# A change to a kernel

A Trainium2 kernel in raw Bass. Each change is traced through the code before it is run; then its result is given, and at the end why.

## The inputs

From the reference program:

~~~python
kernel_name = 'mk_metaformer_d2_conv_nhwc256_r4_8f92ba'
~~~

The reference program's inputs, by name, type and shape:

~~~text
x: float32 [4, 16, 16, 64]
L0_conv_Wq: float32 [64, 64]
L0_conv_Wk: float32 [64, 64]
L0_conv_Wv: float32 [64, 64]
L0_conv_w_lr: float32 [64]
L0_conv_w_forget: float32 [64]
L0_conv_w_eta: float32 [64]
L0_conv_w1_0: float32 [64, 128]
L0_conv_w2_0: float32 [128, 64]
L0_conv_w1_1: float32 [64, 128]
L0_conv_w2_1: float32 [128, 64]
L0_ffn_Wr: float32 [64, 8]
L0_ffn_br: float32 [8]
L0_ffn_ln_g: float32 [8, 64]
L0_ffn_ln_b: float32 [8, 64]
L0_ffn_W1: float32 [8, 64, 256]
L0_ffn_b1: float32 [8, 256]
L0_ffn_W2: float32 [8, 256, 64]
L0_ffn_b2: float32 [8, 64]
L1_conv_w1: float32 [1, 1, 64, 16]
L1_conv_b1: float32 [1, 1, 1, 16]
L1_conv_w2: float32 [3, 3, 64, 16]
L1_conv_b2: float32 [1, 1, 1, 16]
L1_conv_w3: float32 [1, 1, 64, 1]
L1_conv_b3: float32 [1, 1, 1, 1]
L1_ffn_U_i: float32 [64, 64]
L1_ffn_V_i: float32 [64, 64]
L1_ffn_b_i: float32 [64]
L1_ffn_U_f: float32 [64, 64]
L1_ffn_V_f: float32 [64, 64]
L1_ffn_b_f: float32 [64]
L1_ffn_U_c: float32 [64, 64]
L1_ffn_V_c: float32 [64, 64]
L1_ffn_b_c: float32 [64]
L1_ffn_U_o: float32 [64, 64]
L1_ffn_V_o: float32 [64, 64]
L1_ffn_b_o: float32 [64]
~~~

## The kernel

This version passes the check below. Parts that the changes do not touch are left out, as marked.

~~~python
from contextlib import ExitStack
import concourse.bass as bass
from concourse import mybir
import numpy as np
F32 = mybir.dt.float32
ALU = mybir.AluOpType
ACT = mybir.ActivationFunctionType
AX = mybir.AxisListType.X
B, T, C, D = 4, 16, 16, 64
DE = 128
NTOK = B * T * C
NT = NTOK // 128
E, H, HC = 8, 256, 2
W = 16
S = W * W
PADW = W + 2
KAPPA = 0.044715
RT2PI = float(np.sqrt(2.0 / np.pi))
CH = 16
FILL, FILL_N = 3, 512
# ... lines 21 to 29 stand in the diff
PAIRS = (0, 2, 1, 3)
KROW = tuple((LO, HI)[k] for k in KIND)
HROW = tuple((HI, LO)[k] for k in KIND)
COL20 = tuple((slice(DE, DE + D), slice(DE + D, 2 * DE))[k] for k in KIND)
COL21 = tuple((slice(DE + D, 2 * DE), slice(DE, DE + D))[k] for k in KIND)
def wide(ap, n):
    return bass.AP(ap.tensor, ap.offset, [*ap.ap, [0, n]])
def mid(ap, n):
    return bass.AP(ap.tensor, ap.offset, [ap.ap[0], [0, n], *ap.ap[1:]])
def mid2(ap, n):
    return bass.AP(ap.tensor, ap.offset, [*ap.ap[:-1], [0, n], ap.ap[-1]])
def build(nc, i_, out):
    with ExitStack() as ctx:
        def sb(name, shape):
            return ctx.enter_context(nc.sbuf_tensor(name, shape, F32))
        names = {}
        def sem(name):
            if name not in names:
                names[name] = ctx.enter_context(nc.semaphore(name))
# ... lines 49 to 55 stand in the diff
        wr = sb("wr", [128, E])
        br = sb("br", [128, E])
        lng = sb("lng", [128, E])
# ... lines 59 to 84 left out
        xnT = sb("xnT", [128, NTOK])
        th = sb("th", [128, NT, 3])
        logit = sb("logit", [128, NT, 3])
        thx = sb("thx", [128, NT, 3, 8])
        ones = sb("ones", [128, 128])
# ... lines 90 to 93 left out
        QV = sb("QV", [128, NT, 2 * D])
        kk = sb("kk", [128, T, B, 32])
        hT = sb("hT", [128, E, HC, NTOK // 2])
        kf, vn, gram = (hT[:, n, :, :].rearrange("p a c -> p (a c)") for n in range(3))
        kf, vn = (v.rearrange("p (t b c) -> p t b c", t=T, b=B) for v in (kf, vn))
        gram = gram.rearrange("p (t d) -> p t d", t=T)
        qq = sb("qq", [128, NTOK])
# ... lines 101 to 103 left out
        WB = B * 2 * DE
        P = part(0, B, 2 * DE)
        E_ = part(WB, B, 2 * DE)
        Bn = part(2 * WB, B, 2 * DE)
        Pf = part(3 * WB, B, 2 * DE)
        Q = part(4 * WB, B, 2 * DE)
        w2T = sb("w2T", [128, B, DE])
        w1T = sb("w1T", [128, B, D])
        g0T, r0T, g1T, da1T, h1z, dz, dh1z = (sb(n, [128, B, 32]) for n in ("g0T", "r0T", "g1T", "da1T", "h1z", "dz", "dh1z"))
# ... lines 113 to 119 stand in the diff
        a_one = sb("a_one", [1, 2])
        FZ = sb("FZ", [128, 2 * DE])
        FS = sb("FS", [128, 2, DE])
        FW1 = sb("FW1", [128, 2 * DE])
# ... lines 124 to 130 stand in the diff
        XT = KK
        x2A = sb("x2A", [128, NTOK])
        t1T = sb("t1T", [128, NTOK])
# ... lines 134 to 148 left out
        halves = QV[:, :, :].rearrange("p n c -> p (n c)")
# ... lines 150 to 176 left out
        def _(sp):
            sp.dma_start(xs[:, :, :], i_["x"]).then_inc(sem("ld_x"), 16)
            for dst, key, s in ((ident[:, :], "ident", "ld_id"), (wqkv[:, :], "wqkv", "ld_a"),
                                (gmask[:, :, :], "gmask", "ld_g"), (goff[:, :], "goff", "ld_g"), (memw[:, :, :], "memw", "ld_m"),
# ... lines 181 to 192 left out
        def _(pool):
            nc.gpsimd.memset(warm[:, :], 0.0).then_inc(sem("warm"), 1)
            nc.gpsimd.memset(idle[:, :], 0.0)
            nc.gpsimd.memset(xnT[:, :], 0.0).then_inc(sem("idle"), 1)
# ... lines 197 to 202 stand in the diff
            nc.gpsimd.memset(gx[:, :, :, 0], 0.0)
            nc.gpsimd.memset(gx[:, :, :, 1], 1.0)
            nc.gpsimd.memset(gx[:, 0, :, 3], 1.0)
            nc.gpsimd.memset(gx[:, 1, :, 3], 0.0).then_inc(sem("gx_init"), 1)
            for t in (*img, *zim):
                nc.gpsimd.memset(t[:, :, :], 0.0)
            nc.gpsimd.memset(qq[:, :], 0.0).then_inc(sem("cleared"), 1)
# ... lines 210 to 232 stand in the diff
            nc.gpsimd.tensor_tensor(w1g[:, :, :], w1[:, :, :], wide(lng[:, :], 128), ALU.mult).then_inc(sem("w1g"), 1)
            pool.wait_ge(sem("f_y"), 2)
            nc.gpsimd.memset(W3, 0.0).then_inc(sem("zeros3"), 1)
            nc.gpsimd.memset(hist[:, :, :], 0.0).then_inc(sem("h_zeros"), 1)
        @block.tensor
        def _(pe):
            def busy(count, bank):
                for _ in range(count):
                    nc.tensor.matmul(bk[:, bank, 0:512], idle[:, 0:128], idle[:, 128:128 + 512], start=True, stop=True)
            def gap(place, bank, first):
                for _ in range(GAP[place]):
                    nc.tensor.matmul(bk[:, bank, first:512], idle[:, 0:128], idle[:, 128:128 + 512 - first], start=True, stop=True)
            pe.wait_ge(sem("idle"), 1)
            busy(AFTER[2], 7)
            pe.wait_ge(sem("ld_id"), 16)
            pe.wait_ge(sem("ln"), 1)
            for n in range(NT):
                ins = nc.tensor.transpose(bk[0:D, n // 4, (n % 4) * 128:(n % 4 + 1) * 128], xn[:, n, :], ident[:, :])
                if n % 4 == 3:
                    ins.then_inc(sem("xnT_ps"), 1)
            busy(AFTER[4], 7)
            pe.wait_ge(sem("ld_a"), 16)
            for n in range(NT):
# ... lines 256 to 270 stand in the diff
            pe.wait_ge(sem("kk_v"), 1)
            def a0_products(w, k, first):
                for b in PAIRS:
                    c = (b % 2) * C
                    for e in (LO, HI):
                        ins = nc.tensor.matmul(bk[e, KIND[b], c:c + C], w[KROW[b], b, e], k[KROW[b], b, 0:C],
# ... lines 277 to 293 stand in the diff
                    ins = nc.tensor.matmul(bk[32 * b:32 * b + C, 6 + t // 8, c:c + C], kk[LO, t, b, 0:C], kk[LO, t + 1, b, 0:C],
                                           start=True, stop=True, skip_group_check=True)
            ins.then_inc(sem("gram_ps"), 1)
            pe.wait_ge(sem("gates"), 1)
            busy(1, 2)
            pe.wait_ge(sem("masks"), 1)
            def pair(k):
                return slice(2 * k * C, (2 * k + 2) * C)
            for t in range(T):
                n = t + 1
                for k, r in enumerate((HI, LO)):
                    nc.tensor.matmul(bk[r, 2, pair(k)], ident[r, r], kk[r, t, 2 * k:2 * k + 2, 0:C], start=True, stop=False, skip_group_check=True)
# ... lines 306 to 309 left out
                for b in PAIRS:
                    ins = nc.tensor.matmul(bk[HROW[b], 2, b * C:(b + 1) * C], P[:, b, COL20[b]], g0T[:, b, 0:C], start=False, stop=True,
                                           skip_group_check=True)
# ... lines 313 to 319 stand in the diff
                pe.wait_ge(sem("y0"), n)
                gap(1, 0, 128)
                if t:
                    pe.wait_ge(sem("p1_new"), t)
                pe.wait_ge(sem("h1z"), n)
                for b in PAIRS:
                    c = 32 + (b % 2) * C
# ... lines 327 to 340 stand in the diff
                                           skip_group_check=True)
                ins.then_inc(sem("pred_ps"), 1)
                pe.wait_ge(sem("w2T"), n)
                for b in range(B):
                    ins = nc.tensor.transpose(bk[:, 3, b * DE:(b + 1) * DE], P[:, b, 0:DE], ident[:, :])
                ins.then_inc(sem("w1T_ps"), 1)
                pe.wait_ge(sem("dz"), n)
                for b in PAIRS:
                    c = 64 + (b % 2) * C
# ... lines 350 to 356 stand in the diff
                    ins = nc.tensor.transpose(bk[:, 6, 256 + k * DE:256 + (k + 1) * DE],
                                              tile[:, :, :].rearrange("p b c -> p (b c)"), ident[:, :])
                ins.then_inc(sem("toks_ps"), 1)
                pe.wait_ge(sem("da1T"), n)
                pe.wait_ge(sem("w1T"), n)
                for b in PAIRS:
                    ins = nc.tensor.matmul(bk[KROW[b], 2, 64 + b * C:64 + (b + 1) * C], w1T[:, b, :], da1T[:, b, 0:C],
# ... lines 364 to 371 stand in the diff
                for b in range(B):
                    nc.tensor.matmul(bk[32 * b:32 * b + C, 2, 128:128 + DE], dh1z[:, b, 0:C], w2T[:, b, :], start=True, stop=True)
                nc.tensor.transpose(bk[:, 2, 256:256 + DE], dh1z[:, :, :].rearrange("p b c -> p (b c)"), ident[:, :]).then_inc(sem("dg0_ps"), 1)
                pe.wait_ge(sem("toks"), n)
                if t:
                    pe.wait_ge(sem("E_new"), B * t)
# ... lines 378 to 389 stand in the diff
                    nc.tensor.matmul(bk[HROW[b], 4 + b, 0:DE], h1tok[r, HROW[b]], da1tok[r, :], start=True, stop=True)
                pe.wait_ge(sem("da0tok"), n)
                for b in range(B):
                    r = slice(32 * b, 32 * b + C)
                    nc.tensor.matmul(bk[KROW[b], 4 + b, 0:DE], ktok[r, :], da0tok[r, :], start=True, stop=True)
                pe.wait_ge(sem("dh1tok"), n)
                for b in range(B):
                    r = slice(32 * b, 32 * b + C)
# ... lines 398 to 403 stand in the diff
                                                   stop=True, skip_group_check=True)
                    ins.then_inc(sem("a0T"), 1)
            pe.wait_ge(sem("FZ"), 1)
            nc.tensor.matmul(bk[:, 0, 0:2 * DE], dup[:, :], FZ[:, :], start=True, stop=True).then_inc(sem("FW1_ps"), 1)
            busy(AFTER[0], 1)
            pe.wait_ge(sem("FW1"), 1)
            for n in range(2):
                nc.tensor.matmul(bk[:, 2 + n, :], FW1[:, 0:DE], qq[:, n * 512:(n + 1) * 512], start=True,
# ... lines 412 to 422 left out
            for n in range(NT):
# ... lines 424 to 427 left out
                ins = nc.tensor.matmul(bk[:, n // 4, (n % 4) * D:(n % 4 + 1) * D], h1F[:, n * 128:(n + 1) * 128], ident[:, 64:128],
# ... lines 429 to 434 left out
            for c in range(HC):
                nc.tensor.matmul(bk[:, 4 + c, 0:E], ident[:, :], b1[:, c, :], start=True, stop=False, skip_group_check=True)
            for e in range(E):
                for c in range(HC):
                    r = slice(c * D, (c + 1) * D)
                    ins = nc.tensor.matmul(bk[:, 4 + c, e:e + 1], w1[r, e, :], lnb[r, e:e + 1], start=False, stop=True,
                                           skip_group_check=True)
# ... lines 442 to 447 left out
            busy(AFTER[1], 7)
            pe.wait_ge(sem("XT"), 1)
            for n in range(NT):
                ins = nc.tensor.transpose(bk[:, 2 + n // 4, (n % 4) * 128:(n % 4 + 1) * 128], XT[:, n, :], ident[:, :])
# ... lines 452 to 460 left out
            def up_proj(g):
                if g % E == 0:
                    pe.wait_ge(sem("x2A"), 2 * (g // E + 1))
                for c in range(HC):
                    k = g * HC + c
                    r = slice(c * D, (c + 1) * D)
# ... lines 467 to 475 left out
            def down_proj(g):
                hf, e = g // E, g % E
                if e == 0:
                    nc.tensor.matmul(bk[0:D, 2 + hf, :], b2[:, :], W8T[:, hf * 512:(hf + 1) * 512], start=True, stop=False,
                                     skip_group_check=True)
                pe.wait_ge(sem("hw"), g + 1)
                for c in range(HC):
                    ins = nc.tensor.matmul(bk[c * D:(c + 1) * D, 2 + hf, :], w2[:, e, c, :], hT[:, e, c, :],
                                           start=(e == 0 and c == 1), stop=(e == E - 1), skip_group_check=True)
# ... lines 485 to 527 left out
            def taps(bank, kind, src, first, last):
                for k in range(9):
                    ins = nc.tensor.matmul(bk[:, bank, 0:S], cw[:, kind, k, :], src[:, k // 3:k // 3 + W, k % 3:k % 3 + W],
                                           start=(first and k == 0), stop=(last and k == 8), skip_group_check=True)
                return ins
            busy(AFTER[6], 0)
# ... lines 534 to 544 left out
            for g in range(2):
                pe.wait_ge(sem("rz"), g + 1)
                for c in range(2):
                    ins = nc.tensor.transpose(bk[:, 2 + g, c * 128:(c + 1) * 128], rz[g][:, c * 128:(c + 1) * 128], ident[:, :])
                ins.then_inc(sem("A3_ps"), 1)
            busy(AFTER[7], 0)
            pe.wait_ge(sem("ln"), 3)
            for c in range(2):
                for b in range(B):
                    ins = nc.tensor.transpose(bk[0:D, 4 + b // 2, (b % 2 * 2 + c) * 128:(b % 2 * 2 + c + 1) * 128], xn[:, 2 * b + c, :], ident[:, :])
            ins.then_inc(sem("t3T_ps"), 1)
            busy(AFTER[8], 7)
# ... lines 557 to 560 left out
            HALF = (slice(0, D), slice(D, 2 * D))
            def inputs_part(chunk, g):
                nc.tensor.matmul(bk[:, 3 * (chunk % 2) + g, 0:CH * B], lu[:, g, :], t3T[:, chunk * CH:(chunk + 1) * CH, :],
                                 start=True, stop=False, skip_group_check=True)
            def recurrent(s, g, k, n):
                c = s % CH * B
                return nc.tensor.matmul(bk[HALF[n], 3 * (s // CH % 2) + g, c:c + B], lvh[HALF[k], g, :], hist[HALF[k], s, :],
                                        start=False, stop=True, skip_group_check=True)
# ... lines 569 to 591 left out
            for n in range(NT):
                b, c = n // 2, n % 2
                ins = nc.tensor.transpose(bk[:, 7, n * D:(n + 1) * D], hist[0:D, 1 + c * 128:1 + (c + 1) * 128, b], ident[0:D, 0:D])
            ins.then_inc(sem("hs_ps"), 1)
        @block.scalar
        def _(act):
# ... lines 598 to 605 left out
            for n in range(2):
                act.wait_ge(sem("xnT_ps"), n + 1)
                nc.scalar.copy(xnT[0:D, n * 512:(n + 1) * 512], bk[0:D, n, :]).then_inc(sem("xnT"), 1)
            qkv = bk[:, 4:8, :].rearrange("p k (n c) -> p (k n) c", n=2)
# ... lines 610 to 623 stand in the diff
            b3 = bk[:, 3, D:]
            w1T_ps = bass.AP(b3.tensor, b3.offset, [b3.ap[0], [3 * D, 2], [DE, 2], [1, D]])
            def carried(t, bs):
                for b in bs:
                    nc.scalar.activation(Bn[:, b, :], E_[:, b, :], ACT.Copy, scale=gates[:, 0, b, t + 1:t + 2]).then_inc(sem("Bn"), 1)
            for t in range(T):
                n = t + 1
                a0 = bk[:, 0:2, 0:32].rearrange("p k (b c) -> p k b c", b=2)
                a1 = bk[:, 0:2, 32:64].rearrange("p k (b c) -> p k b c", b=2)
                def pairs(tile):
                    return tile[:, :, 0:C].rearrange("p (k b) c -> p k b c", k=2)
                if t == 0:
                    act.wait_ge(sem("pads"), 1)
# ... lines 637 to 648 stand in the diff
                nc.scalar.copy(h1z[:, :, 0:C], bk[:, 2, 0:B * C].rearrange("p (b c) -> p b c", b=B)).then_inc(sem("h1z"), 1)
                act.wait_ge(sem("t0"), n)
                nc.scalar.activation(s0[:, :, :], t0[:, :, :], ACT.Square).then_inc(sem("s0"), 1)
                act.wait_ge(sem("w2T_ps"), n)
                nc.scalar.mul(w2T[:, :, :].rearrange("p b e -> p (b e)"), bk[:, 3, :], 0.5).then_inc(sem("w2T"), 1)
                act.wait_ge(sem("a1T"), n)
                nc.scalar.activation(pairs(g1T), a1, ACT.Gelu_apprx_tanh).then_inc(sem("g1T"), 1)
# ... lines 656 to 663 stand in the diff
                    act.wait_ge(sem("E_new"), B * t - 2)
                    carried(t, (3, 2))
                act.wait_ge(sem("toks_ps"), n)
                nc.scalar.copy(toks[:, :, :], bk[:, 6:8, 256:512]).then_inc(sem("toks"), 1)
                act.wait_ge(sem("late_ps"), n)
                nc.scalar.copy(late[:, :], bk[:, 3, 192:512]).then_inc(sem("late"), 1)
                if 0 < t < T - 1:
                    act.wait_ge(sem("E_new"), B * t)
# ... lines 672 to 681 left out
            for k, dst in enumerate((c1a, c1b, c1a)):
                act.wait_ge(sem("c1_ps"), k + 1)
                nc.scalar.copy(dst[:, :], bk[0:D + 1, 2 + k % 2, 0:D + 1]).then_inc(sem("c1"), 1)
                if k == 0:
                    act.wait_ge(sem("b1e_ps"), 1)
                    nc.scalar.copy(b1e[:, :, :], bk[:, 4:6, 0:E]).then_inc(sem("b1e"), 1)
# ... lines 688 to 690 left out
            for n in range(2):
                act.wait_ge(sem("XT_ps"), n + 1)
                for c in range(2):
                    nc.scalar.copy(x2A[c * D:(c + 1) * D, n * 512:(n + 1) * 512], bk[0:D, 2 + n, :]).then_inc(sem("x2A"), 1)
# ... lines 695 to 707 left out
            for n in range(2):
                nc.scalar.copy(W8T[:, n * 512:(n + 1) * 512], bk[0:E, n, :]).then_inc(sem("W8T"), 1)
# ... lines 710 to 713 left out
            act.wait_ge(sem("ones"), 1)
            for n in range(2):
                act.wait_ge(sem("xcT_ps"), n + 1)
                nc.scalar.copy(xcT[0:D, n * 512:(n + 1) * 512], bk[0:D, 4 + n, :]).then_inc(sem("xcT"), 1)
# ... lines 718 to 728 left out
            for c in range(2):
                nc.scalar.copy(
# ... lines 731 to 733 left out
            for s in range(S):
                cols = slice(s % CH * B, (s % CH + 1) * B)
# ... lines 736 to 743 left out
        def _(dve):
            links, norms = [0], [0]
            def link(ins):
                links[0] += 1
                ins.then_inc(sem("dve"), 1)
                dve.wait_ge(sem("dve"), links[0])
            def newton(y, v, tmp):
                link(nc.vector.tensor_tensor(tmp, y, y, ALU.mult))
                link(nc.vector.scalar_tensor_tensor(tmp, tmp, -0.5, v, ALU.mult, ALU.mult))
                link(nc.vector.scalar_tensor_tensor(y, tmp, 1.5, y, ALU.add, ALU.mult))
            def rstd():
                norms[0] += 1
                dve.wait_ge(sem("std"), norms[0])
                link(nc.vector.reciprocal(sd[:, :], sd[:, :]))
                newton(sd[:, :], rs[:, :], nt[:, 0:NT])
            def norm(src, dst, eps, signal):
                for n in range(NT):
                    ins = nc.vector.bn_stats(bst[:, n, :], src[:, n, :])
                link(ins)
                for n in range(NT):
                    ins = nc.vector.bn_aggr(mv[:, n, :], bst[:, n, :])
                link(ins)
                nc.vector.tensor_scalar(rs[:, :], mv[:, :, 1], eps, None, ALU.add).then_inc(sem("var"), 1)
                nc.vector.tensor_tensor(xc[:, :, :], src, wide(mv[:, :, 0], D), ALU.subtract)
                rstd()
                ins = nc.vector.tensor_tensor(dst, xc[:, :, :], wide(sd[:, :], D), ALU.mult)
# ... lines 770 to 775 left out
            for k in range(2):
                nc.vector.tensor_copy(P[:, 2 * k:2 * k + 2, 0:DE], mid(memw[:, k, 0:DE], 2)).then_inc(sem("p_in"), 1)
                nc.vector.tensor_copy(P[:, 2 * k:2 * k + 2, DE:2 * DE], mid(memw[:, k, DE:2 * DE], 2)).then_inc(sem("p_in"), 1)
# ... lines 779 to 786 stand in the diff
            for k in range(2):
                dve.wait_ge(sem("qksq"), k + 1)
                ins = nc.vector.tensor_reduce(qkr[:, 4 * k:4 * k + 4, :], qksq[:, 4 * k:4 * k + 4, :].rearrange("p n (a c) -> p n a c", a=2),
                                              AX, ALU.add)
            link(ins)
            nc.vector.tensor_scalar(qkv2[:, :, :], qkr[:, :, :], 1e-24, None, ALU.max).then_inc(sem("qk_sq"), 1)
            dve.wait_ge(sem("qk_n"), 1)
            link(nc.vector.reciprocal(qkr[:, :, :], qkr[:, :, :]))
            newton(qkr[:, :, :], qkv2[:, :, :], nt[:, :].rearrange("p (n a) -> p n a", a=2))
            qkv = bk[:, 4:8, :].rearrange("p k (n c) -> p (k n) c", n=2)
            for k in range(2):
                r = slice(4 * k, 4 * k + 4)
                ins = nc.vector.tensor_tensor(KK[:, r, :].rearrange("p n (a c) -> p n a c", a=2), mid2(qkv[:, r, D:2 * D], 2),
                                              wide(wide(qkr[:, r, 1], 2), D), ALU.mult)
                ins.then_inc(sem("KK"), 1)
# ... lines 802 to 832 stand in the diff
                                               ALU.add).then_inc(sem("E_new"), 1)
            for t in range(T):
                n = t + 1
                a0 = bk[:, 0:2, 0:32].rearrange("p k (b c) -> p k b c", b=2)
                a1 = bk[:, 0:2, 32:64].rearrange("p k (b c) -> p k b c", b=2)
# ... lines 838 to 843 stand in the diff
                    if t > 1:
                        dve.wait_ge(sem("Bn"), B * (t - 1))
                    for b in (3, 2):
                        momentum(t, b)
                else:
                    dve.wait_ge(sem("gram_ps"), 1)
                    for k in range(2):
# ... lines 851 to 882 stand in the diff
            nc.vector.tensor_tensor(FS[:, 0, :], P[:, 0, C2], P[:, 1, C2], ALU.add)
            link(nc.vector.tensor_tensor(FS[:, 1, :], P[:, 2, C2], P[:, 3, C2], ALU.add))
            dve.wait_ge(sem("p1_new"), T)
            for k in range(2):
                nc.vector.tensor_tensor(FZ[KROW[2 * k], C1], P[KROW[2 * k], 2 * k, C1], P[KROW[2 * k], 2 * k + 1, C1], ALU.add)
                ins = nc.vector.tensor_tensor(FZ[HROW[2 * k], C2], P[HROW[2 * k], 2 * k, C1], P[HROW[2 * k], 2 * k + 1, C1], ALU.add)
            ins.then_inc(sem("FZ"), 1)
            nc.vector.tensor_tensor(FW2[:, 0:D], FS[:, 0, 0:D], FS[:, 1, D:2 * D], ALU.add)
            link(nc.vector.tensor_tensor(FW2[:, D:2 * D], FS[:, 0, D:2 * D], FS[:, 1, 0:D], ALU.add))
            nc.vector.tensor_scalar(FW2[:, :], FW2[:, :], 1.0 / B, None, ALU.mult).then_inc(sem("FW2"), 1)
            dve.wait_ge(sem("ld_3"), 48)
            nc.vector.tensor_scalar(sc0[:, :, 1:D], mid(w3[:, 0:D - 1], NT), 1.0, None, ALU.add)
            for n in range(2):
                dve.wait_ge(sem("f_h1_ps"), n + 1)
                nc.vector.tensor_tensor(h1F[64:128, n * 512:(n + 1) * 512], bk[64:128, 4 + n, :], qq[KROW[2 * n], n * 512:(n + 1) * 512],
                                        ALU.add).then_inc(sem("f_h1"), 1)
            for n in range(2):
# ... lines 900 to 902 left out
                link(ins)
            link(norm(xs[:, :, :], XT[:, :, D:2 * D], 1e-5, None))
            link(nc.vector.tensor_tensor(st[:, :], sd[:, :], sd[:, :], ALU.mult))
            link(nc.vector.tensor_tensor(rs[:, :], mv[:, :, 1], st[:, :], ALU.mult))
            nc.vector.tensor_scalar(rs[:, :], rs[:, :], 1e-5, None, ALU.add).then_inc(sem("var"), 1)
            rstd()
            nc.vector.tensor_tensor(XT[:, :, 0:D], XT[:, :, D:2 * D], wide(sd[:, :], D), ALU.mult).then_inc(sem("XT"), 1)
# ... lines 910 to 913 left out
            link(nc.vector.tensor_tensor(L[:, :, :], bk[:, 0, 0:NT * E].rearrange("p (n e) -> p n e", n=NT), mid(br[:, :], NT), ALU.add))
            def first_max(src, m, pick):
                link(nc.vector.tensor_reduce(m[:, :], src[:, :, :], AX, ALU.max))
                link(nc.vector.tensor_tensor(eq[:, :, :], src[:, :, :], wide(m[:, :], E), ALU.is_equal))
                flat = "p n e -> p (n e)"
                link(nc.vector.tensor_tensor_scan(cum[:, :, :].rearrange(flat), notfirst[:, :], eq[:, :, :].rearrange(flat),
                                                  0.0, ALU.mult, ALU.add))
                link(nc.vector.scalar_tensor_tensor(pick[:, :, :], cum[:, :, :], 1.0, eq[:, :, :], ALU.is_equal, ALU.mult))
            first_max(L, m1, pick1)
            link(nc.vector.scalar_tensor_tensor(L2[:, :, :], pick1[:, :, :], -3.0e38, L[:, :, :], ALU.mult, ALU.add))
# ... lines 924 to 927 left out
            link(nc.vector.tensor_scalar(p1[:, :], p1[:, :], 0.5, 0.5, ALU.mult, ALU.add))
            link(nc.vector.tensor_tensor(pick1[:, :, :], pick1[:, :, :], wide(p1[:, :], E), ALU.mult))
            link(nc.vector.tensor_tensor(pick2[:, :, :], pick2[:, :, :], wide(p2[:, :], E), ALU.mult))
            nc.vector.tensor_tensor(W8[:, :, :], pick1[:, :, :], pick2[:, :, :], ALU.add).then_inc(sem("W8"), 1)
            link(nc.vector.tensor_tensor(pick3[:, :], ident[:, 0:E], ident[:, 32:32 + E], ALU.add))
            link(nc.vector.tensor_tensor(pick3[:, :], pick3[:, :], ident[:, 64:64 + E], ALU.add))
            nc.vector.tensor_copy(sel.rearrange("p (e m) -> p e m", e=E), wide(pick3[:, :], 128)).then_inc(sem("sel"), 1)
# ... lines 935 to 942 left out
            def split(n):
                cols = slice(n * 512, (n + 1) * 512)
                dve.wait_ge(sem("W8T"), n + 1)
                link(nc.vector.tensor_copy(W3[0:E, cols], W8T[:, cols]))
                link(nc.vector.tensor_tensor(rest[32:32 + E, cols], W8T[:, cols], W3[0:E, cols], ALU.subtract))
                link(nc.vector.tensor_copy(W3[32:32 + E, cols], rest[32:32 + E, cols]))
# ... lines 949 to 951 left out
            def add_back(hf):
                dve.wait_ge(sem("back"), hf + 1)
                link(nc.vector.tensor_tensor(xs[:, 4 * hf:4 * hf + 4, :], xs[:, 4 * hf:4 * hf + 4, :],
                                             bk[:, 2 + hf, 0:4 * D].rearrange("p (n d) -> p n d", n=4), ALU.add))
            for g in range(2 * E):
                dve.wait_ge(sem("hT"), (g + 1) * HC)
                dve.wait_ge(sem("spread"), g + 1)
                nc.vector.tensor_tensor(hT[:, g % E, :, :], hT[:, g % E, :, :], mid(bk[:, g % 2, :], HC), ALU.mult).then_inc(sem("hw"), 1)
# ... lines 960 to 971 left out
            for k, (need, bank) in enumerate(((1, 0), (2, 0), (3, 1))):
# ... lines 973 to 975 left out
            for g in range(2):
# ... lines 977 to 980 left out
                link(ins)
            link(nc.vector.tensor_tensor(prod[:, :, 1:D + 1], A3[:, :, :], mid(w3[:, :], NT), ALU.mult))
            link(nc.vector.tensor_reduce(st[:, :], prod[:, :, 1:D + 1], AX, ALU.add))
            link(nc.vector.tensor_scalar(prod[:, :, 0:1], wide(st[:, :], 1), -1.0, b3n[:, 0:1], ALU.mult, ALU.add))
            link(nc.vector.tensor_tensor_scan(scanned[:, :, :].rearrange("p n d -> p (n d)"), sc0[:, :, :].rearrange("p n d -> p (n d)"),
                                              prod[:, :, :].rearrange("p n d -> p (n d)"), 0.0, ALU.mult, ALU.subtract))
            link(nc.vector.tensor_tensor(xs[:, :, :], xs[:, :, :], scanned[:, :, 0:D], ALU.add))
# ... lines 988 to 1012 left out
def layouts(a):
    f = np.float32
    x = np.asarray(a["x"], f)
    o = {"x": np.ascontiguousarray(x.reshape(NT, 128, D).transpose(1, 0, 2))}
# ... lines 1017 to 1023 stand in the diff
    o["goff"] = np.repeat(off[None, :], 128, axis=0)
    w10, w11, w20, w21 = (np.asarray(a["L0_conv_" + k]) for k in ("w1_0", "w1_1", "w2_0", "w2_1"))
    kinds = [np.concatenate([np.concatenate(rows, axis=0), *cols], axis=1)
             for rows, cols in (((w10, w11), (w20, w21)), ((w11, w10), (w21, w20)))]
    o["memw"] = np.stack(kinds, axis=1)
    o["wr"] = np.asarray(a["L0_ffn_Wr"])
    o["br"] = np.repeat(np.asarray(a["L0_ffn_br"])[None, :], 128, axis=0)
    o["lng"] = np.tile(np.asarray(a["L0_ffn_ln_g"]).T, (2, 1))
    o["lnb"] = np.tile(np.asarray(a["L0_ffn_ln_b"]).T, (2, 1))
    o["w1"] = np.asarray(a["L0_ffn_W1"]).reshape(E, D, HC, 128).transpose(2, 1, 0, 3).reshape(128, E, 128)
    o["b1"] = np.asarray(a["L0_ffn_b1"]).reshape(E, HC, 128).transpose(2, 1, 0)
    o["w2"] = np.asarray(a["L0_ffn_W2"]).reshape(E, HC, 128, D).transpose(2, 0, 1, 3)
    o["b2"] = np.asarray(a["L0_ffn_b2"])
    nf = np.ones((128, NT, E), f)
    nf[:, :, 0] = 0.0
    o["notfirst"] = nf.reshape(128, NT * E)
    w1, b1 = np.asarray(a["L1_conv_w1"])[0, 0], np.asarray(a["L1_conv_b1"])[0, 0, 0]
    ps = np.zeros((4, D + 1, D + 1), f)
    for g in range(4):
        ps[g] = np.eye(D + 1, dtype=f)
        ps[g][:, 16 * g:16 * g + 16] = np.concatenate([w1, b1[None, :]], axis=0)
    o["c1p"] = ps.transpose(2, 0, 1)
    o["c1last"] = ps[3]
    w2 = np.asarray(a["L1_conv_w2"]).reshape(9, D, 16).transpose(1, 0, 2)
    cw = np.zeros((6, B, 32, 9, B, 2, 16), f)
# ... lines 1049 to 1061 left out
    o["cb2"] = np.tile(np.asarray(a["L1_conv_b2"]).reshape(16), 8)[:, None]
    o["w3"] = np.repeat(np.asarray(a["L1_conv_w3"]).reshape(1, D), 128, axis=0)
    o["b3"] = np.repeat(np.asarray(a["L1_conv_b3"]).reshape(1, 1), 128, axis=0)
    lu = np.stack([np.concatenate([a["L1_ffn_U_" + g], np.asarray(a["L1_ffn_b_" + g])[None]], axis=0) for g in "cio"], axis=1)
    o["lu"] = np.tile(lu, (1, 1, 2))
    o["lv"] = np.tile(np.stack([np.asarray(a["L1_ffn_V_" + g]) for g in "cio"], axis=1), (2, 1, 1))
    return {k: np.ascontiguousarray(v) for k, v in o.items()}
def kernel(**inputs):
# ... lines 1070 to 1080 left out
    return np.ascontiguousarray(got.transpose(1, 0, 2)).reshape(B, T, C, D)
~~~

## The check

Each version is built for the chip and then run in the instruction-level simulator with its race detector on. The run must end, and the outputs must be finite and agree with the reference within bounds. A version can fail by a data race, a semaphore race, a deadlock, NaN or inf, wrong values, a read of memory that it has not written, or a refusal by the build. The simulator fills memory that was never written with NaN and refuses most reads of bytes that still belong to an earlier tile. The race detector takes semaphore waits and drains, with what follows from them, as order. Queue order serves between TensorE's matmuls and transposes, except in the row-tile case below; on another engine it does not order a compute instruction's write after an earlier compute instruction's read, whatever the distance. It also counts as data races, when nothing orders them, two engines on one PSUM bank and 32-partition quadrant, reads included; two matmuls from different row tiles of one tiling mode into one bank and quadrant; and two Pool instructions in which different Q7 cores both read or both write the same 16 partitions, the cores being counted from each operand's start partition. A wait on an engine's compute instruction covers its earlier compute instructions. Most reads of SBUF or PSUM bytes last written under another tensor's name are refused, padding included.

## Change 1, to the kernel above

~~~diff
--- before.py
+++ after.py
@@ -21,9 +21,9 @@
 FILL_LAST = 256
 INPUT_STEPS = (2, 6, 10)
 LEAD = 6
-AFTER = (8, 14, 12, 14, 2, 20, 4, 39, 6)
-GAP = (3, 2)
-QKV = 3 * D + 3
+AFTER = (8, 14, 12, 11, 2, 20, 4, 39, 6)
+GAP = (1, 1)
+QKV = 2 * D + 3
 TP = T
 LO, HI = slice(0, D), slice(D, 2 * D)
 KIND = (0, 0, 1, 1)
@@ -49,7 +49,7 @@
             return names[name]
         bk = ctx.enter_context(nc.psum_tensor("bk", [128, 8, 512], F32))
         ident = sb("ident", [128, 128])
-        wqkv = sb("wqkv", [128, QKV])
+        wqkv = sb("wqkv", [128, QKV + D])
         gmask = sb("gmask", [128, 3, 8])
         goff = sb("goff", [128, 3])
         memw = sb("memw", [128, 2, 2 * DE])
@@ -113,7 +113,7 @@
         toks = sb("toks", [128, 2, 2 * DE])
         g1tok, dtok, g0tok, h1tok = (toks[:, n // 2, n % 2 * DE:(n % 2 + 1) * DE] for n in range(4))
         late = sb("late", [128, D + 2 * DE])
-        ktok, r0tok, da1tok = late[:, 0:D], late[:, D:D + DE], late[:, D + DE:]
+        ktok, da1tok, r0tok = late[:, 0:D], late[:, D:D + DE], late[:, D + DE:]
         dh1tok = sb("dh1tok", [128, DE])
         da0tok = sb("da0tok", [128, DE])
         q0, u0, t0, s0, q1, u1, t1g, s1, x1 = (sb(n, [128, B, C]) for n in ("q0", "u0", "t0", "s0", "q1", "u1", "t1g", "s1", "x1"))
@@ -124,7 +124,6 @@
         FW2 = sb("FW2", [128, DE])
         fold = sb("fold", [128, D])
         dup = sb("dup", [128, 128])
-        swap = sb("swap", [128, 128])
         g0F = KK[:, :, :].rearrange("p n c -> p (n c)")
         g1F = QV[:, :, :].rearrange("p n c -> p (n c)")
         h1F = qksq[:, :, :].rearrange("p n c -> p (n c)")
@@ -197,6 +196,8 @@
             pool.wait_ge(sem("ln"), 1)
             for t in (g0T, r0T, g1T, da1T, h1z, dz, dh1z):
                 nc.gpsimd.memset(t[:, :, :], 0.0)
+            for k in range(2):
+                nc.gpsimd.memset(QV[:, 4 * k:4 * k + 4, HROW[2 * k]], 0.0).then_inc(sem("QV_zeros"), 1)
             nc.gpsimd.memset(kk[:, :, :, C:], 0.0)
             nc.gpsimd.memset(Bn[:, :, :], 0.0).then_inc(sem("pads"), 1)
             nc.gpsimd.memset(sc0[:, :, :], 0.0)
@@ -210,23 +211,28 @@
             def decayed(dst, src, t, cols):
                 return nc.gpsimd.tensor_tensor(dst[:, :, cols], src[:, :, cols], wide(gates[:, 1, :, t], DE), ALU.mult)
             C1, C2 = slice(0, DE), slice(DE, 2 * DE)
+            pool.wait_ge(sem("th"), 1)
+            pool.wait_ge(sem("ld_g"), 32)
+            nc.gpsimd.tensor_tensor(thx[:, :, :, :], wide(th[:, :, :], 8), mid(gmask[:, :, :], NT), ALU.mult).then_inc(sem("thx"), 1)
             pool.wait_ge(sem("gates"), 1)
             pool.wait_ge(sem("kk_a"), 1)
             pool.wait_ge(sem("kk_v"), 1)
             nc.gpsimd.tensor_tensor(kf[:, 1:T, :, :], kk[:, 1:T, :, 0:C],
                                     wide(gates[:, 1, :, 0:T - 1].rearrange("p b t -> p t b"), C), ALU.mult).then_inc(sem("k_decayed"), 1)
             pool.wait_ge(sem("p_in"), 4)
-            decayed(Q, P, 0, C2).then_inc(sem("Q2"), 1)
-            decayed(Q, P, 0, C1).then_inc(sem("Q1"), 1)
+            decayed(Q, P, 0, C2).then_inc(sem("Q"), 1)
+            decayed(Q, P, 0, C1).then_inc(sem("Q"), 1)
             for t in range(1, T):
                 pool.wait_ge(sem("p2_new"), t)
                 decayed(Pf, P, t, C2).then_inc(sem("Pf"), 1)
                 pool.wait_ge(sem("p1_new"), t)
                 decayed(Pf, P, t, C1).then_inc(sem("Pf"), 1)
-                pool.wait_ge(sem("E_new"), B * t)
+                pool.wait_ge(sem("E_new"), B * t - 2)
                 pool.wait_ge(sem("Pf"), 2 * t)
-                nc.gpsimd.tensor_tensor(Q[:, :, C2], Pf[:, :, C2], E_[:, :, C2], ALU.add).then_inc(sem("Q2"), 1)
-                nc.gpsimd.tensor_tensor(Q[:, :, C1], Pf[:, :, C1], E_[:, :, C1], ALU.add).then_inc(sem("Q1"), 1)
+                for bs in (slice(2, 4), slice(0, 2)):
+                    if bs.start == 0:
+                        pool.wait_ge(sem("E_new"), B * t)
+                    nc.gpsimd.tensor_tensor(Q[:, bs, :], Pf[:, bs, :], E_[:, bs, :], ALU.add).then_inc(sem("Q"), 1)
             nc.gpsimd.memset(h1F[0:D, :], 0.0).then_inc(sem("h1F_zeros"), 1)
             nc.gpsimd.memset(xcT[:, :], 1.0).then_inc(sem("ones"), 1)
             pool.wait_ge(sem("ld_w1"), 64)
@@ -256,15 +262,30 @@
                 if n % 4 == 0:
                     pe.wait_ge(sem("xnT"), n // 4 + 1)
                 ins = nc.tensor.matmul(bk[:, 4 + n // 2, (n % 2) * 256:(n % 2) * 256 + QKV],
-                                       xnT[:, n * 128:(n + 1) * 128], wqkv[:, :], start=True, stop=True)
+                                       xnT[:, n * 128:(n + 1) * 128], wqkv[:, 0:QKV], start=True, stop=True)
                 if n % 2 == 1:
                     ins.then_inc(sem("qkv_ps"), 1)
+            for k in range(2):
+                r = (HI, LO)[k]
+                nc.tensor.matmul(bk[r, 3, :], wqkv[:, QKV:], xnT[:, k * 512:(k + 1) * 512], start=True, stop=True).then_inc(sem("vT_ps"), 1)
             busy(AFTER[3], 0)
             for k in range(2):
                 pe.wait_ge(sem("KK"), k + 1)
                 for n in range(4 * k, 4 * k + 4):
                     ins = nc.tensor.transpose(bk[:, k, (n % 4) * 128:(n % 4 + 1) * 128], KK[:, n, :], ident[:, :])
                 ins.then_inc(sem("kkT_ps"), 1)
+            pe.wait_ge(sem("QV_zeros"), 2)
+            for k in range(2):
+                pe.wait_ge(sem("QV"), k + 1)
+                for n in range(4 * k, 4 * k + 4):
+                    ins = nc.tensor.transpose(bk[:, 4 + k, (n % 4) * 128:(n % 4 + 1) * 128], QV[:, n, :], ident[:, :])
+            ins.then_inc(sem("qT_ps"), 1)
+            pe.wait_ge(sem("thx"), 1)
+            pe.wait_ge(sem("ones128"), 1)
+            nc.tensor.matmul(bk[:, 2, 0:NT * 24], ones[:, :], thx[:, :, :, :].rearrange("p n g j -> p (n g j)"), start=True,
+                             stop=True).then_inc(sem("gate_ps"), 1)
+            busy(1, 6)
+            busy(1, 7)
             pe.wait_ge(sem("p_in"), 4)
             pe.wait_ge(sem("pads"), 1)
             pe.wait_ge(sem("kk_a"), 1)
@@ -277,17 +298,6 @@
                                                start=first and b % 2 == 0, stop=True, skip_group_check=True)
                 return ins
             a0_products(P, kk[:, 0, :, :], True).then_inc(sem("a0T"), 1)
-            pe.wait_ge(sem("thx"), 1)
-            pe.wait_ge(sem("ones128"), 1)
-            nc.tensor.matmul(bk[:, 2, 0:NT * 24], ones[:, :], thx[:, :, :, :].rearrange("p n g j -> p (n g j)"), start=True,
-                             stop=True).then_inc(sem("gate_ps"), 1)
-            pe.wait_ge(sem("QV"), 4)
-            pe.wait_ge(sem("th"), 1)
-            for n in range(NT):
-                ins = nc.tensor.transpose(bk[:, 3 + n // 4 * 2, (n % 4) * 128:(n % 4 + 1) * 128], QV[:, n, :], ident[:, :])
-            ins.then_inc(sem("qvT_ps"), 1)
-            busy(1, 6)
-            busy(1, 7)
             for t in range(T - 1):
                 for b in range(B):
                     c = t % 8 * B * C + b * C
@@ -313,7 +323,6 @@
                 ins.then_inc(sem("h1_ps"), 1)
                 if t == 0:
                     pe.wait_ge(sem("vn"), 2)
-                    pe.wait_ge(sem("qq"), 2)
                 for b in range(B):
                     ins = nc.tensor.transpose(bk[:, 3, b * DE:(b + 1) * DE], P[:, b, DE:2 * DE], ident[:, :])
                 ins.then_inc(sem("w2T_ps"), 1)
@@ -327,14 +336,14 @@
                     for e in (LO, HI):
                         ins = nc.tensor.matmul(bk[e, KIND[b], c:c + C], P[HROW[b], b, e], h1z[HROW[b], b, 0:C], start=True, stop=True)
                 ins.then_inc(sem("a1T"), 1)
+                for k, r in enumerate((HI, LO)):
+                    nc.tensor.matmul(bk[r, 2, pair(k)], ident[r, r], vn[r, t, 2 * k:2 * k + 2, :], start=False, stop=False, skip_group_check=True)
                 if t:
                     pe.wait_ge(sem("E_new"), B * t - 3)
                 else:
                     pe.wait_ge(sem("gram"), 2)
                 for k, tile in enumerate((g0T, h1z)):
                     nc.tensor.transpose(bk[:, 7, 256 + k * DE:256 + (k + 1) * DE], tile[:, :, :].rearrange("p b c -> p (b c)"), ident[:, :])
-                for k, r in enumerate((HI, LO)):
-                    nc.tensor.matmul(bk[r, 2, pair(k)], ident[r, r], vn[r, t, 2 * k:2 * k + 2, :], start=False, stop=False, skip_group_check=True)
                 pe.wait_ge(sem("g1T"), n)
                 for b in PAIRS:
                     ins = nc.tensor.matmul(bk[HROW[b], 2, b * C:(b + 1) * C], P[:, b, COL21[b]], g1T[:, b, 0:C], start=False, stop=True,
@@ -350,7 +359,9 @@
                     for e in (LO, HI):
                         ins = nc.tensor.matmul(bk[e, KIND[b], c:c + C], w2T[HROW[b], b, e], dz[HROW[b], b, 0:C], start=True, stop=True)
                 ins.then_inc(sem("dg1_ps"), 1)
-                nc.tensor.matmul(bk[:, 2, 64:64 + B * C], swap[:, :], dz[:, :, 0:C], start=True, stop=False, skip_group_check=True)
+                for k, (r, o) in enumerate(((HI, LO), (LO, HI))):
+                    nc.tensor.matmul(bk[o, 2, 64 + 2 * k * C:64 + (2 * k + 2) * C], ident[r, r], dz[r, 2 * k:2 * k + 2, 0:C], start=True,
+                                     stop=False, skip_group_check=True)
                 if t:
                     pe.wait_ge(sem("E_new"), B * t - 2)
                 for k, tile in enumerate((g1T, dz)):
@@ -364,8 +375,9 @@
                                            start=False, stop=True, skip_group_check=True)
                 ins.then_inc(sem("dh1_ps"), 1)
                 nc.tensor.transpose(bk[:, 3, 192:256], kk[LO, t, :, :].rearrange("p b c -> p (b c)"), ident[LO, LO])
-                pe.wait_ge(sem("r0T"), n)
-                for k, tile in enumerate((r0T, da1T)):
+                for k, tile in enumerate((da1T, r0T)):
+                    if k:
+                        pe.wait_ge(sem("r0T"), n)
                     ins = nc.tensor.transpose(bk[:, 3, 256 + k * DE:256 + (k + 1) * DE], tile[:, :, :].rearrange("p b c -> p (b c)"), ident[:, :])
                 ins.then_inc(sem("late_ps"), 1)
                 pe.wait_ge(sem("dh1z"), n)
@@ -378,12 +390,6 @@
                 for b in range(B):
                     r = slice(32 * b, 32 * b + C)
                     nc.tensor.matmul(bk[:, 4 + b, COL21[b]], g1tok[r, :], dtok[r, HROW[b]], start=True, stop=True)
-                if n < T:
-                    if t == 0:
-                        pe.wait_ge(sem("k_decayed"), 1)
-                    a0_products(P, kf[:, n, :, :], True)
-                    if t:
-                        a0_products(E_, kk[:, n, :, :], False)
                 pe.wait_ge(sem("late"), n)
                 for b in range(B):
                     r = slice(32 * b, 32 * b + C)
@@ -398,6 +404,11 @@
                     ins = nc.tensor.matmul(bk[:, 4 + b, COL20[b]], g0tok[r, :], dh1tok[r, KROW[b]], start=True, stop=True)
                 ins.then_inc(sem("grads"), 1)
                 if n < T:
+                    if t == 0:
+                        pe.wait_ge(sem("k_decayed"), 1)
+                    a0_products(P, kf[:, n, :, :], True)
+                    if t:
+                        a0_products(E_, kk[:, n, :, :], False)
                     for k, rows in enumerate((LO, HI)):
                         for e in (LO, HI):
                             ins = nc.tensor.matmul(bk[e, k, 0:32], da0tok[rows, e], gram[rows, t, 32 * k:32 * k + 32], start=False,
@@ -610,14 +621,17 @@
             for k in range(2):
                 act.wait_ge(sem("qkv_ps"), 2 * k + 2)
                 nc.scalar.activation(qksq[:, 4 * k:4 * k + 4, :], qkv[:, 4 * k:4 * k + 4, 0:2 * D], ACT.Square).then_inc(sem("qksq"), 1)
-            nc.scalar.copy(logit[:, :, :], qkv[:, :, 3 * D:QKV]).then_inc(sem("logit"), 1)
-            for k in range(2):
-                nc.scalar.copy(QV[:, 4 * k:4 * k + 4, HROW[2 * k]], qkv[:, 4 * k:4 * k + 4, 2 * D:3 * D]).then_inc(sem("QV"), 1)
+            nc.scalar.copy(logit[:, :, :], qkv[:, :, 2 * D:QKV]).then_inc(sem("logit"), 1)
             act.wait_ge(sem("qk_sq"), 1)
             nc.scalar.activation(qkr[:, :, :], qkv2[:, :, :], ACT.Sqrt).then_inc(sem("qk_n"), 1)
             table(ACT.Gelu_apprx_tanh)
             act.wait_ge(sem("logit"), 1)
             nc.scalar.activation(th[:, :, :], logit[:, :, :], ACT.Tanh, scale=0.5).then_inc(sem("th"), 1)
+            for k in range(2):
+                h = HROW[2 * k]
+                act.wait_ge(sem("vT_ps"), k + 1)
+                nc.scalar.mul(vn[h, :, 2 * k:2 * k + 2, :].rearrange("p t b c -> p b t c"),
+                              bk[h, 3, :].rearrange("p (b t c) -> p b t c", b=2, t=T), -1.0).then_inc(sem("vn"), 1)
             act.wait_ge(sem("kkT_ps"), 1)
             nc.scalar.copy(kk[:, :, 0:2, 0:C].rearrange("p t b c -> p b t c"),
                            bk[:, 0, :].rearrange("p (b t c) -> p b t c", b=2, t=T)).then_inc(sem("kk_a"), 1)
@@ -637,12 +651,6 @@
                 act.wait_ge(sem("a0T"), n)
                 nc.scalar.activation(pairs(g0T), a0, ACT.Gelu_apprx_tanh).then_inc(sem("g0T"), 1)
                 nc.scalar.activation(pairs(q0), a0, ACT.Square).then_inc(sem("q0"), 1)
-                if t == 0:
-                    act.wait_ge(sem("qvT_ps"), 1)
-                    for k in range(2):
-                        h = HROW[2 * k]
-                        nc.scalar.mul(vn[h, :, 2 * k:2 * k + 2, :].rearrange("p t b c -> p b t c"),
-                                      bk[h, 3 + 2 * k, :].rearrange("p (b t c) -> p b t c", b=2, t=T), -1.0).then_inc(sem("vn"), 1)
                 act.wait_ge(sem("u0"), n)
                 nc.scalar.activation(t0[:, :, :], u0[:, :, :], ACT.Tanh, scale=RT2PI * KAPPA).then_inc(sem("t0"), 1)
                 act.wait_ge(sem("h1_ps"), n)
@@ -656,8 +664,6 @@
                 nc.scalar.activation(pairs(q1), a1, ACT.Square).then_inc(sem("q1"), 1)
                 act.wait_ge(sem("u1"), n)
                 nc.scalar.activation(t1g[:, :, :], u1[:, :, :], ACT.Tanh, scale=RT2PI * KAPPA).then_inc(sem("t1"), 1)
-                act.wait_ge(sem("t1"), n)
-                nc.scalar.activation(s1[:, :, :], t1g[:, :, :], ACT.Square).then_inc(sem("s1"), 1)
                 act.wait_ge(sem("w1T_ps"), n)
                 nc.scalar.copy(w1T[:, :, :].rearrange("p (k j) e -> p k j e", k=2), w1T_ps).then_inc(sem("w1T"), 1)
                 if 0 < t < T - 1:
@@ -779,8 +785,6 @@
             nc.vector.memset(og[:, :], 0.0)
             nc.vector.memset(ones[:, :], 1.0).then_inc(sem("ones128"), 1)
             dve.wait_ge(sem("ld_id"), 16)
-            nc.vector.tensor_copy(swap[:, 0:D], ident[:, D:2 * D])
-            nc.vector.tensor_copy(swap[:, D:2 * D], ident[:, 0:D])
             for k in range(2):
                 nc.vector.tensor_tensor(dup[:, k * D:(k + 1) * D], ident[:, 0:D], ident[:, D:2 * D], ALU.add)
             nc.vector.tensor_tensor(fold[:, :], ident[:, 0:D], ident[:, D:2 * D], ALU.add).then_inc(sem("masks"), 1)
@@ -802,31 +806,28 @@
             def unit_q(k):
                 r = slice(4 * k, 4 * k + 4)
                 return nc.vector.tensor_tensor(QV[:, r, KROW[2 * k]], qkv[:, r, 0:D], wide(qkr[:, r, 0], D), ALU.mult)
-            unit_q(0).then_inc(sem("QV"), 1)
+            for k in range(2):
+                unit_q(k).then_inc(sem("QV"), 1)
             dve.wait_ge(sem("pads"), 1)
             dve.wait_ge(sem("kkT_ps"), 2)
             nc.vector.tensor_copy(kk[:, :, 2:4, 0:C].rearrange("p t b c -> p b t c"),
                                   bk[:, 1, :].rearrange("p (b t c) -> p b t c", b=2, t=T)).then_inc(sem("kk_v"), 1)
-            dve.wait_ge(sem("ld_g"), 32)
-            dve.wait_ge(sem("th"), 1)
-            nc.vector.tensor_tensor(thx[:, :, :, :], wide(th[:, :, :], 8), mid(gmask[:, :, :], NT), ALU.mult).then_inc(sem("thx"), 1)
-            unit_q(1).then_inc(sem("QV"), 1)
             dve.wait_ge(sem("gate_ps"), 1)
             nc.vector.tensor_tensor(gates[:, :, :, :].rearrange("p g b t -> p g (b t)").rearrange("p g (n j) -> p g n j", j=8),
                                     bk[:, 2, 0:NT * 24].rearrange("p (n g j) -> p g n j", n=NT, g=3), wide(wide(goff[:, :], NT), 8),
                                     ALU.add).then_inc(sem("gates"), 1)
-            dve.wait_ge(sem("qvT_ps"), 1)
+            dve.wait_ge(sem("qT_ps"), 1)
             dve.wait_ge(sem("cleared"), 1)
             for k in range(2):
-                nc.vector.tensor_copy(qq[KROW[2 * k], k * 512:(k + 1) * 512], bk[KROW[2 * k], 3 + 2 * k, :]).then_inc(sem("qq"), 1)
+                nc.vector.tensor_copy(qq[KROW[2 * k], k * 512:(k + 1) * 512], bk[KROW[2 * k], 4 + k, :]).then_inc(sem("qq"), 1)
             C1, C2 = slice(0, DE), slice(DE, 2 * DE)
-            y0, z0, y1, z1 = (bk[:, 4, 256 + 64 * n:256 + 64 * (n + 1)].rearrange("p (b c) -> p b c", b=B) for n in range(4))
+            y0, z0, v1, z1 = (bk[:, 4, 256 + 64 * n:256 + 64 * (n + 1)].rearrange("p (b c) -> p b c", b=B) for n in range(4))
             h1_ps = bk[:, 2, 0:64].rearrange("p (b c) -> p b c", b=B)
             dh1_ps = bk[:, 2, 64:128].rearrange("p (b c) -> p b c", b=B)
             def four(tile):
                 return tile.rearrange("p (k b) c -> p k b c", k=2)
             def first_weights(t):
-                dve.wait_ge(sem("Q1"), t)
+                dve.wait_ge(sem("Q"), 2 * t)
                 nc.vector.tensor_tensor(P[:, :, C1], Q[:, :, C1], bk[:, 4:8, C1], ALU.add).then_inc(sem("p1_new"), 1)
             def momentum(t, b):
                 nc.vector.scalar_tensor_tensor(E_[:, b, :], bk[:, 4 + b, 0:2 * DE], gates[:, 0, b, t:t + 1], Bn[:, b, :], ALU.mult,
@@ -838,6 +839,8 @@
                 dg1 = bk[:, 0:2, 64:96].rearrange("p k (b c) -> p k b c", b=2)
                 dve.wait_ge(sem("q0"), n)
                 nc.vector.scalar_tensor_tensor(four(u0), four(q0), 1.0 / KAPPA, a0, ALU.add, ALU.mult).then_inc(sem("u0"), 1)
+                if t == 0:
+                    dve.wait_ge(sem("qq"), 2)
                 nc.vector.scalar_tensor_tensor(four(y0), four(q0), 1.0 / (3 * KAPPA), a0, ALU.add, ALU.mult).then_inc(sem("y0"), 1)
                 if t:
                     first_weights(t)
@@ -851,32 +854,30 @@
                         nc.vector.tensor_copy(gram[:, 8 * k:8 * k + 8, :], bk[:, 6 + k, :].rearrange("p (t d) -> p t d", t=8)).then_inc(sem("gram"), 1)
                 dve.wait_ge(sem("q1"), n)
                 nc.vector.scalar_tensor_tensor(four(u1), four(q1), 1.0 / KAPPA, a1, ALU.add, ALU.mult).then_inc(sem("u1"), 1)
-                nc.vector.scalar_tensor_tensor(four(y1), four(q1), 1.0 / (3 * KAPPA), a1, ALU.add, ALU.mult).then_inc(sem("y1"), 1)
+                nc.vector.scalar_tensor_tensor(v1, q1[:, :, :], 1.0 / (3 * KAPPA), g1T[:, :, 0:C], ALU.add, ALU.mult).then_inc(sem("v1"), 1)
                 dve.wait_ge(sem("pred_ps"), n)
                 nc.vector.tensor_tensor(dz[:, :, 0:C], h1_ps, wide(gates[:, 2, :, t], C), ALU.mult).then_inc(sem("dz"), 1)
-                dve.wait_ge(sem("s0"), n)
-                dve.wait_ge(sem("y0"), n)
-                link(nc.vector.scalar_tensor_tensor(z0, s0[:, :, :], -1.0, y0, ALU.add, ALU.mult))
-                nc.vector.scalar_tensor_tensor(r0T[:, :, 0:C], z0, -3 * KAPPA * RT2PI, t0[:, :, :], ALU.mult, ALU.add).then_inc(sem("r0T"), 1)
-                dve.wait_ge(sem("s1"), n)
-                dve.wait_ge(sem("y1"), n)
-                link(nc.vector.scalar_tensor_tensor(z1, s1[:, :, :], -1.0, y1, ALU.add, ALU.mult))
-                link(nc.vector.scalar_tensor_tensor(x1[:, :, :], z1, -3 * KAPPA * RT2PI, t1g[:, :, :], ALU.mult, ALU.add))
+                dve.wait_ge(sem("t1"), n)
+                dve.wait_ge(sem("v1"), n)
+                link(nc.vector.scalar_tensor_tensor(z1, t1g[:, :, :], -1.0, v1, ALU.add, ALU.mult))
+                link(nc.vector.scalar_tensor_tensor(x1[:, :, :], z1, -6 * KAPPA * RT2PI, t1g[:, :, :], ALU.mult, ALU.add))
                 dve.wait_ge(sem("dg1_ps"), n)
                 nc.vector.scalar_tensor_tensor(da1T[:, :, 0:C].rearrange("p (k b) c -> p k b c", k=2), four(x1), 1.0, dg1, ALU.add,
                                                ALU.mult).then_inc(sem("da1T"), 1)
-                if t:
-                    momentum(t, 1)
+                dve.wait_ge(sem("s0"), n)
+                link(nc.vector.scalar_tensor_tensor(z0, s0[:, :, :], -1.0, y0, ALU.add, ALU.mult))
+                nc.vector.scalar_tensor_tensor(r0T[:, :, 0:C], z0, -3 * KAPPA * RT2PI, t0[:, :, :], ALU.mult, ALU.add).then_inc(sem("r0T"), 1)
                 dve.wait_ge(sem("dh1_ps"), n)
                 nc.vector.tensor_copy(dh1z[:, :, 0:C], dh1_ps).then_inc(sem("dh1z"), 1)
                 if t:
-                    momentum(t, 0)
+                    for b in (1, 0):
+                        momentum(t, b)
                 dve.wait_ge(sem("dg0_ps"), n)
                 dve.wait_ge(sem("late"), n)
                 nc.vector.scalar_tensor_tensor(da0tok[:, :], r0tok, 1.0, bk[:, 2, 128:128 + DE], ALU.add, ALU.mult).then_inc(sem("da0tok"), 1)
                 nc.vector.tensor_copy(dh1tok[:, :], bk[:, 2, 256:256 + DE]).then_inc(sem("dh1tok"), 1)
                 dve.wait_ge(sem("grads"), n)
-                dve.wait_ge(sem("Q2"), n)
+                dve.wait_ge(sem("Q"), 2 * n)
                 nc.vector.tensor_tensor(P[:, :, C2], Q[:, :, C2], bk[:, 4:8, C2], ALU.add).then_inc(sem("p2_new"), 1)
             first_weights(T)
             dve.wait_ge(sem("p2_new"), T)
@@ -1017,7 +1018,7 @@
     o["ident"] = np.eye(128, dtype=f)
     pad = ((0, 128 - D), (0, 0))
     gate_w = np.stack([a["L0_conv_w_eta"], a["L0_conv_w_forget"], a["L0_conv_w_lr"]], axis=1)
-    o["wqkv"] = np.pad(np.concatenate([a["L0_conv_Wq"], a["L0_conv_Wk"], a["L0_conv_Wv"], gate_w], axis=1), pad)
+    o["wqkv"] = np.pad(np.concatenate([a["L0_conv_Wq"], a["L0_conv_Wk"], gate_w, a["L0_conv_Wv"]], axis=1), pad)
     lr = -0.1 * 2.0 / (C * D)
     scale, off = np.array([0.5 / C, -0.5 / C, lr * 0.5 / C], f), np.array([0.5, 0.5, lr * 0.5], f)
     o["gmask"] = np.kron(np.eye(8, dtype=f), np.ones((16, 1), f))[:, None, :] * scale[None, :, None]
~~~

### Trace

1. Hunks in order.
 - Constants: AFTER[3] 14→11, GAP (1,1), QKV 195→131; `wqkv` stays 195 wide.
 - `late` views: da1tok and r0tok exchange places. `swap` is removed.
 - Pool: zeroes QV's HROW columns (sem QV_zeros), takes over `thx`, and fills Q by batch halves under one sem Q.
 - PE: v comes transposed straight from a matmul into bank 3 (vT_ps); qT goes into banks 4 and 5; gate matmul and busy move earlier; the vn matmul moves ahead of the E_new wait; swap becomes two 64-row matmuls; the r0T wait moves; a0_products goes after grads.
 - ACT: vn from bank 3 early; s1 is gone.
 - DVE: unit_q earlier, qq from banks 4 and 5, v1 for y1, r0T and momentum(1) later, some waits dropped.
 - Host: wqkv columns reordered.

2. Columns. The host gives Wq 0:64, Wk 64:128, gates 128:131, Wv 131:195. `wqkv[:, 0:QKV]` is 131 wide, logit reads `2 * D:QKV` = 3 columns, and `wqkv[:, QKV:]` is 64. All rows are padded to 128 and xnT was memset whole. Consistent.

3. vT. k=0 puts tokens 0..511 (batches 0,1) on HI of bank 3, k=1 batches 2,3 on LO. ACT reads `bk[h, 3, :]` with h = HROW[0] = HI, then LO, after vT_ps 1 and 2. PE later reads `vn[r, t, 2 * k:2 * k + 2, :]` with r = HI, LO: the same bytes. The next PE write of bank 3 is the w2T transpose, after `vn` 2. The dropped qq wait guarded bank 3 against DVE, which no longer reads that bank. Closed.

4. QV and banks 4 and 5. Could a transpose land in bank 4 while qkv is still read? PE waits QV 1: unit_q(0) is done and DVE's earlier KK reads with it. ACT's qksq and logit precede the Sqrt that signals qk_n, which DVE awaited. unit_q(1) reads banks 6 and 7 only; busy on 6 and 7 follows QV 2. The HROW columns come from Pool's memsets, awaited by QV_zeros 2. qq reads `bk[KROW[2 * k], 4 + k, :]`, where the KROW columns of QV land. Correct.

5. y0 occupies bank 4 columns 256:320, which the qq copy at t=0 also reads. DVE queue order does not settle a write after a read, but `dve.wait_ge(sem("qq"), 2)` stands before y0. PE's first write to banks 4 and 5 after that is in step 0's grads, after dh1z, a later DVE instruction.

6. thx on Pool: Pool waits th and ld_g 32; operands are SBUF. DVE lost its own ld_g wait but reads goff: gate_ps follows PE's thx wait, which follows Pool's ld_g wait. Ordered. Cycle? th needs only logit and the ACT queue; neither needs Pool's later work. Gates then reads bank 2 after gate_ps, and busy(1,2) waits for gates.

7. Sem Q. Two at t=0, two per t: 2(t+1). first_weights(1) needs 2, first_weights(8) 16, first_weights(16) 32 = 2+2·15. P C2 in step t waits 2(t+1). Reaching 2n takes every increment so far, so both halves are complete. Does Q get overwritten while read? Pool first waits p2_new t and p1_new t, the last readers. E_new B*t-2 means batches 3 and 2, matching `slice(2, 4)`; B*t then covers 1 and 0. Pf 2t covers both Pf halves. No cycle: E_new does not wait for that step's Q.

8. New swap. k=0 writes LO rows, columns 64:96 (batches 0,1) from dz HI; k=1 HI rows, columns 96:128 from dz LO. dh1 accumulates at `bk[KROW[b], 2, 64 + b * C...]`: b=0,1 LO columns 64:96, b=2,3 HI columns 96:128, exactly where bits were set. But `dh1_ps` is copied on all 128 partitions: who writes HI rows of 64:96? `busy(1, 2)` wrote zeros over all of `bk[:, 2, 0:512]` after the gates. Clearing has_written leaves data. Among the printed lines no later matmul in the time loop writes those halves. Earlier, swap put dz's other half there, itself zero because h1_ps's other half is from the same busy. Same values.

9. Row tiles: vn uses LO rows into LO quadrants of bank 2, swap k=0 HI rows into LO. Are these ordered? PE waits dz, DVE's dz waited pred_ps, a PE instruction after vn. The reverse pair, into the next step's kk matmuls, is separated by dh1z, which waited dh1_ps. The two swap matmuls take different quadrants. Closed.

10. vn matmul moved: it still follows h1z n, so ACT's read of bank 2 is over, and still precedes pred.

11. Derivative. v1 = (q+1/(3κ))·g with g = 0.5·a(1+t). z1 = (t−1)·v1 = 0.5(t²−1)·a·(q+1/(3κ)); times −6κ√(2/π) this equals the old −3 form. q1's wait covers g1T, earlier on ACT. z1 waits t1 and v1; x1 follows a link. Each DVE instruction has at most one PSUM tensor input. ACT's next g1T lies behind a1T, which is behind DVE's y0 of that step, and DVE has by then waited for its links past v1.

12. Dropped `y0` wait before z0: s0 covers u0 only. Yet the two links for z1 and x1 have waited on DVE instructions later than y0, and a wait covers earlier ones. Closed there. z0 is linked before r0T.

13. late. PE writes ktok at bank 3 192:256, da1T 256:384, r0T 384:512; views are 0:64, 64:192, 192:320. They match. PE waits r0T only for k=1; r0T needs s0 and the dg1 chain, no late_ps. No cycle.

14. momentum(1),(0) after dh1z: PE touches banks 5 and 4 only after E_new B*t. At t=0 without that wait, dh1z follows r0T, the last bank 4 scratch access, and PE waited dh1z. For t≥1 momentum(0) follows r0T too. Order 3,2,1,0 keeps B*t-3 and B*t-2 meaning banks 7 and 6.

15. a0_products after grads: P C1 is from p1_new t, E_ complete by E_new B*t, bank 0/1 readers done (da1T precedes dh1z). The dg1 matmuls from the other row tile are behind da1T. DVE's next P C1 write follows q0, hence a0T. k_decayed is still awaited at t=0.

16. All suspicions close. The riskiest new access is the dh1_ps read of halves no longer written each step, closed by `busy(1, 2)` covering bank 2 with zeros. Unprinted users of removed names are the residual doubt. The forecast is a pass.

Verdict before the run: it passes the check (chance of passing: 86 in 100).

### Result

The version passed the check.

## Why change 1 passed

A near version failed with a data race:

~~~text
RaceCondition: Single-core race (core 0)
WRITE(bk) without proper synchronization with prior op READ(bk) which is DVE instruction #46, but this WRITE is only synchronized with DVE instructions through #44.
Prior Instruction I-7574 : DVE TensorCopy wait:S[cleared]>=1 out=[dt.float32@qq_set:[[1024, 64], [1, 512]]] in=[dt.float32@bk_set+2048:[[4096, 64], [1, 512]]]  update:S[qq]++1
[cut]
~~~

From that version to this one:

~~~diff
--- before.py
+++ after.py
@@ -840,4 +840,6 @@
                 dve.wait_ge(sem("q0"), n)
                 nc.vector.scalar_tensor_tensor(four(u0), four(q0), 1.0 / KAPPA, a0, ALU.add, ALU.mult).then_inc(sem("u0"), 1)
+                if t == 0:
+                    dve.wait_ge(sem("qq"), 2)
                 nc.vector.scalar_tensor_tensor(four(y0), four(q0), 1.0 / (3 * KAPPA), a0, ALU.add, ALU.mult).then_inc(sem("y0"), 1)
                 if t:
~~~

It could most easily have broken in PSUM bank 4. This change moves the transposed q to `bk[:, 4 + k, ...]`, so the copy into `qq` now reads all 512 columns of bank 4 on LO for k = 0. `y0` is a view of the same bank, columns 256:320 on all partitions, and DVE writes it in step 0 soon after that copy. Both instructions are DVE's. By the check's stated rule, queue order on DVE does not order a write after an earlier read. `if t == 0: dve.wait_ge(sem("qq"), 2)` gives the order: two increments exist, one per copy, so 2 covers both.

The near version lacks exactly these two lines. Its message names the prior read: a TensorCopy into `qq` on 64 partitions from element 2048 = 4·512 of `bk`, which is the k = 0 copy. The writer was synchronized only through DVE #44, while the read is #46. The message is cut before the writer; it is likely the step 0 `y0` instruction.

Before the change, the copy read `bk[KROW[2 * k], 3 + 2 * k, :]`, banks 3 and 5, so it shared no bytes with `y0`. Later steps need no new wait, since DVE has already passed this one.

On a chip. No chip run of this version is shown, and a pass in the simulator leaves that open.

The trace in hindsight. The forecast was right. Step 5 decided it: it found `y0` in columns that the `qq` copy also reads, refused DVE queue order, and closed on the `qq` wait, the very lines that the near version lacks. Step 16 ranks the `dh1_ps` read as riskiest, but step 5 had already closed the place where the near version failed. Step 8 is limited to "the printed lines", because some PE lines of the time loop are left out, and step 16 leaves unprinted users of removed names open; the pass settles both for the simulator.

To carry over. When a change moves a PSUM result into a bank that already holds scratch views, look for a semaphore wait between the last read of that result and the first scratch write, even when both are on the Vector engine, because the race check does not take its queue order for a write after a read.
